# A change to a kernel

A Trainium2 kernel in Tile. Each change is traced through the code before it is run; then its result is given, and at the end why.

## The inputs

From the reference program:

~~~python
kernel_name = 'mk_hybrid_d1_jaxref_r8_c8e238'
~~~

The reference program's inputs, by name, type and shape:

~~~text
L0_attn_a_x: float32 [4, 512, 256]
L0_attn_a_W_Q: float32 [16, 256, 128]
L0_attn_a_W_K: float32 [16, 256, 128]
L0_attn_a_W_V: float32 [16, 256, 128]
L0_attn_a_W_O: float32 [16, 128, 256]
L0_attn_a_b_Q: float32 [16, 128]
L0_attn_a_b_K: float32 [16, 128]
L0_attn_a_b_V: float32 [16, 128]
L0_attn_a_b_O: float32 [256]
L0_attn_b_Wqa: float32 [256, 64]
L0_attn_b_Wqb: float32 [64, 3072]
L0_attn_b_Wkva: float32 [256, 128]
L0_attn_b_Wkvb: float32 [64, 4096]
L0_attn_b_Wout: float32 [2048, 256]
L0_ffn_conv_w: float32 [256, 2]
L0_ffn_Wq: float32 [256, 128]
L0_ffn_Wk: float32 [256, 128]
L0_ffn_Wv: float32 [256, 256]
L0_ffn_Wg: float32 [256, 256]
L0_ffn_router_w: float32 [16, 16, 2]
L0_ffn_Wout: float32 [256, 256]
~~~

## The kernel

This version passes the check below. Parts that the changes do not touch are left out, as marked.

~~~python
import math
from contextlib import ExitStack
import numpy as np
import concourse.bass as bass
import concourse.tile as tile
from concourse import mybir
from concourse._compat import with_exitstack
from concourse.masks import make_causal_mask, make_identity
F32 = mybir.dt.float32
AF = mybir.ActivationFunctionType
ALU = mybir.AluOpType
AX = mybir.AxisListType
PSUM = bass.MemoryType.PSUM
DRAM = bass.MemoryType.DRAM
P = 128
B, S, D = 4, 512, 256
NT = S // P
DC = D // P
H = 16
DH = 128
RANK = 64
NOPE, ROPE, VDIM = 128, 64, 128
QHEAD = NOPE + ROPE
HDK, HDV = 8, 16
DK, DV = 128, 256
NIN = 2 * DK + 2 * DV + H
# ... lines 27 to 29 left out
def network(ctx: ExitStack, tc: tile.TileContext, ins: dict, out: bass.AP):
    nc = tc.nc
    const = ctx.enter_context(tc.tile_pool(name="const", bufs=1))
    xpool = ctx.enter_context(tc.tile_pool(name="x", bufs=1))
    xtpool = ctx.enter_context(tc.tile_pool(name="xT", bufs=4))
    lnpool = ctx.enter_context(tc.tile_pool(name="ln", bufs=2))
    gpool = ctx.enter_context(tc.tile_pool(name="g", bufs=1))
    wpool = ctx.enter_context(tc.tile_pool(name="w", bufs=1))
    small = ctx.enter_context(tc.tile_pool(name="small", bufs=4))
    dram = ctx.enter_context(tc.tile_pool(name="dram", bufs=1, space=DRAM))
    psum = ctx.enter_context(tc.tile_pool(name="psum", bufs=1, space=PSUM))
    def ps_sc():
        return psum.tile([P, 512], F32, tag="sc", name="ps_sc", bufs=3)
    def ps_tp():
        return psum.tile([P, 512], F32, tag="tp", name="ps_tp", bufs=2)
    def ps_mm():
        return psum.tile([P, 512], F32, tag="mm", name="ps_mm", bufs=3)
    ctx.enter_context(tc.manual_schedule())
    x = [
# ... lines 49 to 55 stand in the diff
        slots.update({f"squares{i}": 5 * D, f"turned{i}": 5 * D})
    for i in range(4):
        slots[f"zT{i}"] = 2 * S
    def slot(tag, name, cols=None):
        return wpool.tile([P, slots[tag]], F32, tag=tag, name=name)[:, : cols or slots[tag]]
    def load_x(b):
        for t in range(NT):
            nc.sync.dma_start(x[b][t], ins["x"][b, t * P : (t + 1) * P, :])
    load_x(0)
    ident = const.tile([P, P], F32, name="ident")
# ... lines 66 to 72 stand in the diff
    def run(job):
        for _ in job:
            pass
    class Lane:
        def __init__(self):
# ... lines 78 to 130 stand in the diff
    first_block = [k * NT - k * (k - 1) // 2 for k in range(NT)]
    def attention_full(events, prologue):
        HG = 4
# ... lines 134 to 144 stand in the diff
            nc.sync.dma_start(wv[g], ins["a_wv"][:, :, h * DH : (h + HG) * DH])
        def load_output(g):
            h = HG * g % H
# ... lines 148 to 157 stand in the diff
        load_x(1)
        mask = slot("mask", "mask_a")
        nc.gpsimd.memset(mask[:, : S - P], 0.0)
        nc.gpsimd.tensor_copy(mask[:, S - P :], causal)
        scale = 1.0 / math.sqrt(DH)
        bq = wpool.tile([P, H], F32, name="bq")
        xTs = {}
        def keep(b):
            def take(xT):
                xTs[b] = xT
            return take
        def take_bias(b):
            def take():
# ... lines 171 to 177 stand in the diff
            b = HG * g // H
            if t == 0:
                values[g] = slot(f"v{g % 2}", "v").rearrange("p (t n) -> p t n", t=NT)
            pv = ps_mm()
            for c in range(DC):
                nc.tensor.matmul(
                    pv,
                    lhsT=xTs[b][:, c, t * P : (t + 1) * P],
                    rhs=wv[g][:, c, :],
                    start=(c == 0),
                    stop=(c == DC - 1),
                )
            nc.scalar.copy(values[g][:, t, :], pv)
        def project(u, w):
            b, h = units[u]
            ps = ps_mm()
            for c in range(DC):
                nc.tensor.matmul(
                    ps,
                    lhsT=w[u // 2][:, c, (u % 2) * DH : (u % 2 + 1) * DH],
# ... lines 198 to 201 left out
            if w is wq:
                queries[u] = slot(f"qT{u % 2}", "qT")
# ... lines 204 to 209 left out
        def score(u, t):
# ... lines 211 to 217 left out
            ps = ps_sc()
# ... lines 219 to 228 left out
            nc.scalar.activation(
# ... lines 230 to 233 left out
                scale=-1.0,
                accum_out=total[:, t : t + 1],
            )
        def divide(u):
            pr, _, total = probs[u]
# ... lines 239 to 245 left out
        def turn(u, k):
# ... lines 247 to 255 left out
        def carry(u):
            turned[u] = slot(f"turned{u % 2}", "probsT").rearrange("p (j n b) -> p j n b", j=NQ, b=Q)
            sq = squares.pop(u)
# ... lines 259 to 261 left out
        def mix(u):
# ... lines 263 to 267 left out
            for k in range(NT):
                f, m = first_block[k], NT - k
                nc.tensor.matmul(
                    z[:, :, k:, :],
                    lhsT=v[:, k, j * DH : (j + 1) * DH],
# ... lines 273 to 276 left out
            if u % 2 == 0:
                pair = slot(f"zT{u // 2 % 4}", "zT").rearrange(
                    "p (h t i b) -> p h t i b", h=2, i=NQ, b=Q
                )
                zTs[u], zTs[u + 1] = pair[:, 0], pair[:, 1]
            nc.vector.tensor_scalar(
                zTs[u].rearrange("p t i b -> p i t b"), z, bias[:, 2, h : h + 1], None, ALU.add
            )
        def output(g, t):
            b = HG * g // H
            po = ps_mm()
            for i in range(HG):
                nc.tensor.matmul(
                    po[:, :D],
                    lhsT=zTs[HG * g + i][:, t].rearrange("p i b -> p (i b)"),
                    rhs=wo[g][:, i, :],
                    start=(i == 0),
                    stop=(i == HG - 1),
# ... lines 295 to 317 stand in the diff
                for t in range(3):
                    score(i, t)
            if before:
                for k in range(3):
# ... lines 322 to 370 stand in the diff
            per_head, per_head, [[P, DC], [-HDV, H]], ALU.is_ge, 0.0, base=0, channel_multiplier=1
        )
# ... lines 373 to 392 stand in the diff
                )
        nc.scalar.activation(
            w_in[:, :, NIN - H :],
            ps[:, : DC * H].rearrange("p (d h) -> p d h", d=DC),
            AF.Copy,
# ... lines 398 to 553 stand in the diff
                )
# ... lines 555 to 587 stand in the diff
                for odd in range(2):
                    to = block * 32 + odd * 16
                    at = odd * 32 + block * 16
                    rows = slice(i * RANK + to, i * RANK + to + 16)
                    nc.sync.dma_start(cos[rows], ins["c_cos"][RANK + at : RANK + at + 16])
                    other = (1 - odd) * 32 + block * 16
                    nc.sync.dma_start(sin[rows], ins["c_sin"][RANK + other : RANK + other + 16])
# ... lines 595 to 601 stand in the diff
                    for odd in range(2):
# ... lines 603 to 645 stand in the diff
        def load_first():
            wqa = slot("bo", "wqa").rearrange("p (c i r) -> p c i r", c=DC, i=2)
            for i in range(2):
                nc.sync.dma_start(wqa[:, :, i, :], ins["b_wqa"])
            lw["wqa"] = wqa
        def load_tables():
            cos, sin, wkv = slot("wq0", "cos"), slot("wq1", "sin"), slot("wk0", "wkv")
            nc.sync.dma_start(wkv, tables[:, 2 * S :])
            nc.sync.dma_start(cos, tables[:, :S])
            nc.sync.dma_start(sin, tables[:, S : 2 * S])
            wq = slot("wv0", "wqb")
            nc.sync.dma_start(wq, to_queries)
            lw["cos"], lw["sin"] = (a.rearrange("p (i q) -> p i q", q=32) for a in (cos, sin))
            lw["wkv"] = wkv.rearrange("p (c a i r) -> p c a i r", c=DC, a=2, i=2)
            lw["wq"] = wq.rearrange("r (o p s k) -> r o p s k", o=OCT, p=4, s=2)
        def load_last():
            lw["wvo"] = []
            for o in range(OCT):
                part = slot(f"wo{o}", "wvo")
                nc.sync.dma_start(part, to_output[o])
                lw["wvo"].append(part.rearrange("p (i d) -> p i d", i=4))
        def buffers():
            mask = lw["mask"] = slot("mask", "mask_b")
# ... lines 669 to 689 stand in the diff
            nc.scalar.copy(first[lower], rank[lower])
            nc.scalar.copy(second[upper], rank[upper])
            def rest():
                nc.vector.stream_shuffle(t2, t2, partner)
                nc.gpsimd.tensor_tensor(second[lower], t1[lower], t2[lower], ALU.add)
                nc.gpsimd.tensor_tensor(first[upper], t1[upper], t2[upper], ALU.add)
            return rest
        def compress_queries(b):
            qas[b] = slot("wk1", "qa")
            ps = ps_mm()
            for c in range(DC):
                nc.tensor.matmul(
                    ps,
                    lhsT=lw["wqa"][:, c].rearrange("p i r -> p (i r)"),
# ... lines 704 to 707 left out
            nc.scalar.activation(qas[b], ps, AF.Copy, scale=scale)
        def compress_keys(b):
            pk = [ps_mm() for _ in range(2)]
            for i in range(2):
                for c in range(DC):
                    nc.tensor.matmul(
                        pk[i],
                        lhsT=lw["wkv"][:, c, i].rearrange("p i r -> p (i r)"),
# ... lines 716 to 752 left out
        def score(u, i):
            b, o, s, t = units[u]
            q, kT, probs = queries[b, o][s], keys[b][s], lw["probs"][t]
# ... lines 756 to 761 left out
            ps = ps_sc()[:, :m]
# ... lines 763 to 772 left out
            nc.scalar.activation(
# ... lines 774 to 777 left out
                scale=-1.0,
                accum_out=total[:, i : i + 1],
            )
        def divide(u):
            t = units[u][3]
            probs = lw["probs"][t]
# ... lines 784 to 790 left out
        def turn(u, k):
            t = units[u][3]
            pt = ps_tp()
# ... lines 794 to 799 left out
            to = lw["probsT"][k][:, t % 2, :]
# ... lines 801 to 823 left out
        def output(b, o, t):
# ... lines 825 to 833 left out
            nc.vector.tensor_tensor(x[b][t], x[b][t], po[:, :D], ALU.add)
        def prologue(stage):
            if stage == -2:
                load_first()
            elif stage == -1:
                load_tables()
            elif stage == 0:
                compress_queries(0)
                compress_keys(0)
                buffers()
            elif stage == 1:
                compress_values(0)
                for p in range(2):
                    project(0, 0, p)()
            elif stage == 2:
                for p in range(2, 4):
                    project(0, 0, p)()
        def loop():
            load_last()
            more_buffers()
            for u in range(n + 2):
                octet, j = divmod(u, 8)
                b, jb = divmod(u, per_batch)
# ... lines 857 to 867 stand in the diff
                    divide(u)
                if rest:
# ... lines 870 to 876 stand in the diff
                    for t in range(j - 2, j):
                        output(*octets[octet - 1], t)
                if u >= n:
                    for t in range(2 * (u - n), 2 * (u - n) + 2):
                        output(*octets[-1], t)
                if b + 1 < B:
                    if jb == 9:
                        compress_queries(b + 1)
                    if jb == 10:
# ... lines 886 to 892 stand in the diff
    complete = set()
    def keep_lowrank(b):
        def take(xT):
            lowrank_in[b] = xT
        return take
    def finished(layer, l):
        complete.add((layer, l))
        if layer == 0 and l > 1:
# ... lines 901 to 912 stand in the diff
            work.add(gated_weights(), lowrank_weights())
        if b and b < B and h == 6:
            norms.add(norm(b - 1, then_gated(0, b - 1)))
        if (b, h) == (B - 1, 0):
# ... lines 917 to 924 stand in the diff
            assert (0, 1) in complete
            norms.add(norm(1, keep_lowrank(1)))
        if b and jb == 5:
            norms.add(norm(b - 1, then_gated(1, b - 1, store)))
    def store(b, t):
        nc.sync.dma_start(out[b, t * P : (t + 1) * P, :], x[b][t])
# ... lines 931 to 940 stand in the diff
    theta = f(10000.0) ** (f(-2.0) * j / f(ROPE))
    ang = (np.arange(S, dtype=f)[None, :] * theta[:, None].astype(f)).astype(f)
    c, s = np.cos(ang).astype(f), np.sin(ang).astype(f)
    cos = np.concatenate([np.ones((RANK, S), f), c, c])
    sin = np.concatenate([np.zeros((RANK, S), f), -s, s])
    inv = f(1.0) / f(10000.0) ** (np.arange(0, HDK, 2, dtype=f) / f(HDK))
    ang = (np.arange(1, B, dtype=f)[:, None] * inv[None, :].astype(f)).astype(f)
    rot = np.stack([np.cos(ang), np.sin(ang)]).astype(f)
    return {"c_cos": cos, "c_sin": sin, "c_rot": rot}
def _layout(inp):
    def rows(w):
# ... lines 952 to 954 left out
    def heads(w):
        return w.transpose(1, 0, 2).reshape(D, H * DH)
    wqb = a("L0_attn_b_Wqb").reshape(RANK, H, QHEAD)
    wkvb = a("L0_attn_b_Wkvb").reshape(RANK, H, NOPE + VDIM)
    wkva = a("L0_attn_b_Wkva")
    pe = wkva[:, RANK:]
    even, odd = np.arange(0, ROPE, 2), np.arange(1, ROPE, 2)
    straight, swapped = np.concatenate([even, odd]), np.concatenate([odd, even])
    qpe = wqb[:, :, NOPE:]
# ... lines 964 to 987 left out
def kernel(**inputs):
# ... lines 989 to 992 left out
    arrays, ins = {}, {}
    for name, v in laid.items():
        arrays[f"in_{name}_dram"] = v
        ins[name] = nc.dram_tensor(
# ... lines 997 to 1003 left out
~~~

## The check

Each version is built for the chip and then run in the instruction-level simulator with its race detector on. The run must end, and the outputs must be finite and agree with the reference within bounds. A version can fail by a data race, a semaphore race, a deadlock, NaN or inf, wrong values, a read of memory that it has not written, or a refusal by the build. The simulator fills memory that was never written with NaN and refuses most reads of bytes that still belong to an earlier tile. Tile gives a tile its slot at its first write; tiles of one tag take their slots in the order in which the code first writes them, while other ready work may be reordered; a deadlock over slots is found when the kernel is built.

## Change 1, to the kernel above

~~~diff
--- before.py
+++ after.py
@@ -49,7 +49,7 @@
         [xpool.tile([P, D], F32, tag=f"x{b}_{t}", name=f"x{b}_{t}") for t in range(NT)]
         for b in range(B)
     ]
-    slots = dict(bo=D, mask=S, probs_0=S, probs_2=3 * S, val0=D, val1=D)
+    slots = dict(bo=D, mask=S, probs_0=S, probs_2=3 * S, val0=D, val1=D, turns=2 * S)
     for i in range(2):
         slots.update({f"wq{i}": S, f"wk{i}": S, f"wv{i}": 2 * S, f"wo{i}": 2 * S})
         slots.update({f"qT{i}": S, f"kT{i}": S, f"v{i}": 4 * S, f"probs{i}": 4 * S})
@@ -66,7 +66,7 @@
     make_identity(nc, ident)
     causal = const.tile([P, P], F32, name="causal")
     make_causal_mask(nc, causal, MASK)
-    minus_half = const.tile([P, NT * H], F32, name="minus_half")
+    minus_half = const.tile([P, 8], F32, name="minus_half")
     nc.gpsimd.memset(minus_half, -0.5)
     def new_xT():
         return xtpool.tile([P, DC, S], F32, tag="xT", name="xT")
@@ -78,53 +78,52 @@
             self.jobs = []
         def add(self, *jobs):
             self.jobs.extend(jobs)
-        def step(self, times=1):
-            while times and self.jobs:
+        def step(self):
+            while self.jobs:
                 try:
-                    next(self.jobs[0])
-                    times -= 1
+                    return next(self.jobs[0])
                 except StopIteration:
                     self.jobs.pop(0)
     norms, work = Lane(), Lane()
-    def norm(b, take, per=1, extra=None):
+    def beside(times=1):
+        for _ in range(times):
+            (norms if norms.jobs else work).step()
+    def norm(b, take, extra=None):
         stats = lnpool.tile([P, NT, 6], F32, name="stats")
         mv = lnpool.tile([P, NT, 2], F32, name="mv")
         for t in range(NT):
             nc.vector.bn_stats(stats[:, t, :], x[b][t])
             nc.vector.bn_aggr(mv[:, t, :], stats[:, t, :])
-            if t % per == per - 1:
-                yield
+            yield
         rstd = lnpool.tile([P, NT], F32, name="rstd")
         nc.gpsimd.tensor_scalar(rstd, mv[:, :, 1], EPS, None, ALU.add)
         nc.gpsimd.tensor_tensor(rstd, rstd, minus_half[:, :NT], ALU.pow)
         shift = lnpool.tile([P, NT], F32, name="shift")
         nc.gpsimd.tensor_tensor(shift, mv[:, :, 0], rstd, ALU.mult)
         nc.gpsimd.tensor_scalar(shift, shift, -1.0, 1.0, ALU.mult, ALU.mult)
-        normed = []
-        for t in range(NT):
-            xn = lnpool.tile([P, D], F32, name="xn", bufs=4)
+        yield
+        xT = new_xT()
+        def normalise(t):
+            xn = lnpool.tile([P, D], F32, name="xn")
             nc.gpsimd.tensor_scalar(
                 xn, x[b][t], rstd[:, t : t + 1], shift[:, t : t + 1], ALU.mult, ALU.add
             )
-            normed.append(xn)
-        if extra:
-            extra()
-        yield
-        xT = new_xT()
-        for t in range(NT):
+            return xn
+        def transpose(t, xn):
             pt = ps_tp()
             for c in range(DC):
-                nc.tensor.transpose(
-                    pt[:, c * P : (c + 1) * P], normed[t][:, c * P : (c + 1) * P], ident
-                )
-            src = pt[:, : DC * P].rearrange("p (c s) -> p c s", c=DC)
-            dst = xT[:, :, t * P : (t + 1) * P]
-            if t % 2:
-                nc.scalar.copy(dst, src)
-            else:
-                nc.vector.tensor_copy(dst, src)
+                nc.tensor.transpose(pt[:, c * P : (c + 1) * P], xn[:, c * P : (c + 1) * P], ident)
+            copy = nc.scalar.copy if t % 2 else nc.vector.tensor_copy
+            copy(xT[:, :, t * P : (t + 1) * P], pt[:, : DC * P].rearrange("p (c s) -> p c s", c=DC))
+        for t in range(0, NT, 2):
+            normed = [normalise(t), normalise(t + 1)]
+            if extra and t + 2 == NT:
+                extra()
+            yield
+            for i in range(2):
+                transpose(t + i, normed[i])
+            yield
         take(xT)
-        yield
     Q = 32
     NQ = P // Q
     NB = NT * (NT + 1) // 2
@@ -134,11 +133,11 @@
         units = [(b, h) for b in range(B) for h in range(H)]
         n = len(units)
         wq, wk, wv, wo = {}, {}, {}, {}
-        def load_pair(p):
+        def load_pair(p, w):
             h = 2 * p % H
-            for w, name in ((wq, "wq"), (wk, "wk")):
-                w[p] = slot(f"{name}{p % 2}", name).rearrange("p (c n) -> p c n", c=DC)
-                nc.sync.dma_start(w[p], ins["a_" + name][:, :, h * DH : (h + 2) * DH])
+            name = "wq" if w is wq else "wk"
+            w[p] = slot(f"{name}{p % 2}", name).rearrange("p (c n) -> p c n", c=DC)
+            nc.sync.dma_start(w[p], ins["a_" + name][:, :, h * DH : (h + 2) * DH])
         def load_values(g):
             h = HG * g % H
             wv[g] = slot(f"wv{g % 2}", "wv").rearrange("p (c n) -> p c n", c=DC)
@@ -148,10 +147,11 @@
             wo[g] = slot(f"wo{g % 2}", "wo").rearrange("p (h n) -> p h n", h=HG)
             nc.sync.dma_start(wo[g], ins["a_wo"][:, h : h + HG, :])
         load_values(0)
-        load_pair(0)
+        load_pair(0, wq)
+        load_pair(0, wk)
         bias = wpool.tile([P, 3, H], F32, name="bias")
         nc.sync.dma_start(bias, ins["a_b"])
-        load_pair(1)
+        load_pair(1, wq)
         load_values(1)
         bo = slot("bo", "bo")
         nc.sync.dma_start(bo, ins["a_bo"].partition_broadcast(P))
@@ -171,7 +171,7 @@
                 for t in range(NT):
                     nc.gpsimd.tensor_tensor(x[b][t], x[b][t], bo, ALU.add)
             return take
-        run(norm(0, keep(0), per=NT))
+        run(norm(0, keep(0)))
         nc.vector.tensor_scalar(bq, bias[:, 0, :], scale, None, ALU.mult)
         values, queries, keys, probs, squares, turned, zTs = {}, {}, {}, {}, {}, {}, {}
         def project_values(g, t):
@@ -295,23 +295,26 @@
                 )
             nc.vector.tensor_tensor(x[b][t], x[b][t], po[:, :D], ALU.add)
         groups = n // HG
+        def load(i):
+            b, h = divmod(i, H)
+            if h == 5 and b + 2 < B:
+                load_x(b + 2)
+            pair = (i + 3) // 2
+            if pair < n // 2:
+                load_pair(pair, (wk, wq)[i % 2])
+            if i % HG == 2 and i // HG + 2 < groups:
+                load_values(i // HG + 2)
+            if i % HG == 0 and 0 < i <= n:
+                load_output(i // HG - 1)
         for t in range(NT):
             project_values(0, t)
         project(0, wq)
         project(0, wk)
         take_bias(0)()
         for i in range(n + 3):
-            if i % 2 and (i + 3) // 2 < n // 2:
-                load_pair((i + 3) // 2)
-            if i % HG == 1 and i // HG + 2 < groups:
-                load_values(i // HG + 2)
-            if i % HG == 2 and i // HG < groups:
-                load_output(i // HG)
             b, h = divmod(i, H)
             if h == 0 and b + 1 < B:
                 norms.add(norm(b + 1, keep(b + 1), extra=take_bias(b + 1)))
-            if h == 2 and b + 2 < B:
-                load_x(b + 2)
             events(i, b, h)
             now, before = i < n, 0 < i <= n
             if now:
@@ -322,49 +325,55 @@
                     turn(i - 1, k)
             if i + 1 < n:
                 project(i + 1, wq)
+            beside()
             if now:
                 score(i, 3)
             if before:
                 turn(i - 1, 3)
                 carry(i - 1)
+            load(i)
+            if i >= n - 1:
+                prologue(i - n)
+            beside(2 if b > 1 else 1)
             if i + 1 < n:
                 project(i + 1, wk)
             if now:
                 divide(i)
-            work.step(2 if b >= B - 1 and h >= 12 else 1)
-            if i >= n:
-                prologue(i - n)
+            g, t = divmod(i - 1, HG)
+            if i and g + 1 < groups and t:
+                project_values(g + 1, t)
+            beside()
             if 1 < i < n + 2:
                 mix(i - 2)
-            g, t = divmod(i - 1, HG)
-            if i and g + 1 < groups:
+            if i and g + 1 < groups and not t:
                 project_values(g + 1, t)
+            beside(2 if b > 1 else 1)
             g, t = divmod(i - HG - 2, HG)
             if 0 <= g < groups:
                 for tt in range(t, NT if i == n + 2 else t + 1):
                     output(g, tt)
-            norms.step()
     w_in = const.tile([P, DC, NIN], F32, name="w_in")
     w_out = const.tile([P, DC, D], F32, name="w_out")
     conv = const.tile([P, DC, 2], F32, name="conv")
     rot = const.tile([P, 2, B - 1, HDK // 2], F32, name="rot")
-    gslots = dict(w0=1024, w1=1024, cx=1024, q=NT * DK, gd=NT * (DV + H))
-    gslots.update({f"kv{l}": NT * (DK + DV) for l in range(B)})
-    def wide(tag, name=None, cols=None):
-        return gpool.tile([P, gslots[tag]], F32, tag=tag, name=name or tag)[:, : cols or gslots[tag]]
+    HT = NT // 2
+    gslots = dict(w0=HT * DV, w1=HT * DV, cx=DC * HT * P, q=HT * DK, gd=HT * (DV + H))
+    gslots.update({f"kv{l}": HT * (DK + DV) for l in range(B)})
+    def wide(tag, half, name=None, cols=None):
+        tile_ = gpool.tile([P, gslots[tag]], F32, tag=f"{tag}_{half}", name=name or tag)
+        return tile_[:, : cols or gslots[tag]]
     def gated_weights():
         nc.sync.dma_start(w_in[:, :, : NIN - H], ins["f_in"])
+        nc.sync.dma_start(conv, ins["f_conv"])
+        yield
         nc.sync.dma_start(w_out, ins["f_out"])
-        nc.sync.dma_start(conv, ins["f_conv"])
         nc.sync.dma_start(rot, ins["c_rot"].partition_broadcast(P))
-        wvT = wide("q", "wvT").rearrange("p (c d) -> p c d", c=DC)
-        nc.sync.dma_start(wvT, ins["f_wvT"])
+        wvT = [wide("q", c, "wvT") for c in range(DC)]
+        for c in range(DC):
+            nc.sync.dma_start(wvT[c], ins["f_wvT"][:, c, :])
         rw = gpool.tile([P, DC, 2], F32, name="rw")
         nc.sync.dma_start(rw, ins["f_router"])
         yield
-        yield
-        diff = gpool.tile([P, DC], F32, name="diff")
-        nc.vector.tensor_tensor(diff, rw[:, :, 0], rw[:, :, 1], ALU.subtract)
         per_head = gpool.tile([P, DC, H], F32, name="per_head")
         nc.gpsimd.memset(per_head, 1.0)
         nc.gpsimd.affine_select(
@@ -373,20 +382,23 @@
         nc.gpsimd.affine_select(
             per_head, per_head, [[-P, DC], [HDV, H]], ALU.is_ge, 0.0, base=HDV - 1, channel_multiplier=-1
         )
-        nc.scalar.mul(w_in[:, :, : NIN - H], w_in[:, :, : NIN - H], 0.5)
-        nc.scalar.mul(w_out, w_out, 0.5)
-        yield
+        yield
+        yield
+        diff = gpool.tile([P, DC], F32, name="diff")
+        nc.vector.tensor_tensor(diff, rw[:, :, 0], rw[:, :, 1], ALU.subtract)
         for c in range(DC):
             nc.vector.tensor_scalar(
                 per_head[:, c, :], per_head[:, c, :], diff[:, c : c + 1], None, ALU.mult
             )
-        yield
+        nc.scalar.mul(w_in[:, :, : NIN - H], w_in[:, :, : NIN - H], 0.5)
+        yield
+        nc.scalar.mul(w_out, w_out, 0.5)
         ps = ps_mm()
         for d in range(DC):
             for c in range(DC):
                 nc.tensor.matmul(
                     ps[:, d * H : (d + 1) * H],
-                    lhsT=wvT[:, c, d * P : (d + 1) * P],
+                    lhsT=wvT[c][:, d * P : (d + 1) * P],
                     rhs=per_head[:, c, :],
                     start=(c == 0),
                     stop=(c == DC - 1),
@@ -398,156 +410,195 @@
             scale=0.5,
         )
         yield
+        mean = gpool.tile([P, DC, H], F32, name="mean")
+        for c in range(DC):
+            by_head = w_in[:, c, 2 * DK : 2 * DK + DV].rearrange("p (h d) -> p h d", d=HDV)
+            nc.vector.tensor_reduce(mean[:, c, :], by_head, AX.X, ALU.add)
+            nc.vector.tensor_scalar(mean[:, c, :], mean[:, c, :], 1.0 / HDV, None, ALU.mult)
+            nc.vector.tensor_tensor(
+                by_head, by_head, mean[:, c, :].unsqueeze(2).to_broadcast([P, H, HDV]), ALU.subtract
+            )
+            yield
     history = {}
-    def gated(layer, l, xT, xT_before, after=None):
-        cx = wide("cx").rearrange("p (c s) -> p c s", c=DC)
+    def gated(layer, l, xT, xT_before, half, after, by_power=True):
+        tiles = range(half * HT, (half + 1) * HT)
+        rows = slice(half * HT * P, (half + 1) * HT * P)
+        def little(name, cols, tag=None):
+            return gpool.tile([P, cols], F32, tag=f"{tag or name}_{half}", name=name)
+        cx = wide("cx", half).rearrange("p (c s) -> p c s", c=DC)
         for c in range(DC):
-            nc.vector.tensor_scalar(cx[:, c, :], xT[:, c, :], conv[:, c, 1:2], None, ALU.mult)
-            if l:
+            nc.gpsimd.tensor_scalar(
+                cx[:, c, :], xT[:, c, rows], conv[:, c, 1:2], 1.0, ALU.mult, ALU.mult
+            )
+        yield
+        if l:
+            for c in range(DC):
                 nc.vector.scalar_tensor_tensor(
-                    cx[:, c, :], xT_before[:, c, :], conv[:, c, 0:1], cx[:, c, :], ALU.mult, ALU.add
-                )
-        yield
-        th = wide("w0").rearrange("p (c s) -> p c s", c=DC)
+                    cx[:, c, :], xT_before[:, c, rows], conv[:, c, 0:1], cx[:, c, :], ALU.mult, ALU.add
+                )
+            yield
+        th = wide("w0", half, "th").rearrange("p (c s) -> p c s", c=DC)
         nc.scalar.activation(th, cx, AF.Tanh, scale=0.5)
         yield
         nc.vector.scalar_tensor_tensor(cx, th, 1.0, cx, ALU.add, ALU.mult)
         yield
-        q = wide("q").rearrange("p (t k) -> p t k", t=NT)
-        kv = wide(f"kv{l}", "kv").rearrange("p (t k) -> p t k", t=NT)
-        gd = wide("gd").rearrange("p (t k) -> p t k", t=NT)
-        for t in range(NT):
-            pa, pb = ps_mm(), ps_mm()
-            for ps, lo, hi in ((pa, 0, 512), (pb, 512, NIN)):
+        q = wide("q", half).rearrange("p (t k) -> p t k", t=HT)
+        kv = wide(f"kv{l}", half, "kv").rearrange("p (t k) -> p t k", t=HT)
+        gd = wide("gd", half).rearrange("p (t k) -> p t k", t=HT)
+        for i in range(HT):
+            for lo, hi in ((0, 512), (512, NIN)):
+                ps = ps_mm()
                 for c in range(DC):
                     nc.tensor.matmul(
                         ps[:, : hi - lo],
-                        lhsT=cx[:, c, t * P : (t + 1) * P],
+                        lhsT=cx[:, c, i * P : (i + 1) * P],
                         rhs=w_in[:, c, lo:hi],
                         start=(c == 0),
                         stop=(c == DC - 1),
                     )
-            nc.scalar.copy(q[:, t, :], pa[:, :DK])
-            nc.scalar.copy(kv[:, t, :], pa[:, DK:])
-            nc.scalar.copy(gd[:, t, :], pb[:, : DV + H])
-            if t % 2:
+                if lo:
+                    nc.scalar.copy(gd[:, i, :], ps[:, : DV + H])
+                else:
+                    nc.scalar.copy(q[:, i, :], ps[:, :DK])
+                    nc.scalar.copy(kv[:, i, :], ps[:, DK:])
                 yield
         gate, dl = gd[:, :, :DV], gd[:, :, DV:]
-        thq = wide("w0")[:, : NT * DK].rearrange("p (t k) -> p t k", t=NT)
-        thg = wide("w1").rearrange("p (t v) -> p t v", t=NT)
-        nc.scalar.activation(thq, q, AF.Tanh, scale=0.5)
-        nc.scalar.activation(thg, gate, AF.Tanh, scale=0.5)
+        turn_tmp = wide("cx", half, "turn")
         def rotate(a):
             qk = a.rearrange("p t (a f j) -> p t a f j", f=2, j=HDK // 2)
-            part = [P, NT, H, HDK // 2]
+            part = [P, HT, H, HDK // 2]
             lo, hi = qk[:, :, :, 0, :], qk[:, :, :, 1, :]
             cos, sin = (
                 rot[:, i, l - 1, :].unsqueeze(1).unsqueeze(1).to_broadcast(part) for i in range(2)
             )
-            size = NT * H * HDK // 2
+            size = HT * H * HDK // 2
             tmp = [
-                wide_part.rearrange("p (t a j) -> p t a j", t=NT, a=H)
-                for wide_part in (turn_tmp[:, i * size : (i + 1) * size] for i in range(4))
+                turn_tmp[:, i * size : (i + 1) * size].rearrange("p (t a j) -> p t a j", t=HT, a=H)
+                for i in range(4)
             ]
             for dst, a_, b_ in ((0, lo, cos), (1, hi, sin), (2, hi, cos), (3, lo, sin)):
                 nc.gpsimd.tensor_tensor(tmp[dst], a_, b_, ALU.mult)
+                if dst == 1:
+                    yield
+            yield
             nc.gpsimd.tensor_tensor(lo, tmp[0], tmp[1], ALU.subtract)
             nc.gpsimd.tensor_tensor(hi, tmp[2], tmp[3], ALU.add)
-        turn_tmp = wide("cx", "turn")
+            yield
+        turn_k = rotate(kv[:, :, :DK]) if l else iter(())
+        thq = wide("w0", half, "thq", HT * DK).rearrange("p (t k) -> p t k", t=HT)
+        thg = wide("w1", half, "thg").rearrange("p (t v) -> p t v", t=HT)
+        nc.scalar.activation(thq, q, AF.Tanh, scale=0.5)
+        r = little("r", HT * H, f"r{l}")
+        by_tile = [r[:, i * H : (i + 1) * H] for i in range(HT)]
+        nc.vector.tensor_scalar(r.rearrange("p (t h) -> p t h", t=HT), dl, -(2.0**-25), None, ALU.is_ge)
+        history[layer, l, half] = kv, r
+        gap = little("gap", HT * H)
+        nc.vector.scalar_tensor_tensor(
+            gap.rearrange("p (t h) -> p t h", t=HT), dl, -1.0, dl, ALU.mult, ALU.max
+        )
+        next(turn_k, None)
+        yield
+        nc.scalar.activation(thg, gate, AF.Tanh, scale=0.5)
+        e = gpool.tile([P, B, HT * H], F32, tag=f"e_{half}", name="e")
+        for m in range(l + 1):
+            nc.vector.tensor_tensor(e[:, m], r, history[layer, m, half][1], ALU.is_equal)
+        next(turn_k, None)
+        yield
+        nc.vector.scalar_tensor_tensor(q, thq, 1.0, q, ALU.add, ALU.mult)
+        nc.scalar.activation(gap, gap, AF.Tanh, scale=0.5)
+        next(turn_k, None)
+        yield
+        count = little("count", HT * H)
         if l:
-            rotate(kv[:, :, :DK])
-        r = gpool.tile([P, NT, H], F32, tag=f"r{l}", name="r")
-        nc.vector.tensor_scalar(r, dl, -(2.0**-25), None, ALU.is_ge)
-        history[layer, l] = kv, r
-        e = gpool.tile([P, B, NT, H], F32, tag="e", name="e")
-        for m in range(l + 1):
-            nc.vector.tensor_tensor(e[:, m], r, history[layer, m][1], ALU.is_equal)
-        count = gpool.tile([P, NT, H], F32, tag="count", name="count")
-        if l:
-            nc.vector.tensor_reduce(
-                count, e[:, : l + 1].rearrange("p m t h -> p t h m"), AX.X, ALU.add
-            )
+            nc.vector.tensor_reduce(count, e[:, : l + 1].rearrange("p m h -> p h m"), AX.X, ALU.add)
         else:
             nc.vector.tensor_copy(count, e[:, 0])
-        gap = gpool.tile([P, NT, H], F32, tag="gap", name="gap")
-        nc.vector.scalar_tensor_tensor(gap, dl, -1.0, dl, ALU.mult, ALU.max)
-        yield
-        nc.vector.scalar_tensor_tensor(q, thq, 1.0, q, ALU.add, ALU.mult)
-        nc.vector.scalar_tensor_tensor(gate, thg, 1.0, gate, ALU.add, ALU.mult)
         nc.vector.reciprocal(count, count)
-        nc.scalar.activation(gap, gap, AF.Tanh, scale=0.5)
-        yield
-        if l:
-            rotate(q)
         nc.vector.tensor_scalar(gap, gap, 1.0, HDK**-0.5 / 4, ALU.add, ALU.mult)
         nc.vector.tensor_tensor(gap, gap, count, ALU.mult)
+        turn_q = rotate(q) if l else iter(())
+        next(turn_q, None)
+        yield
+        nc.vector.scalar_tensor_tensor(gate, thg, 1.0, gate, ALU.add, ALU.mult)
+        next(turn_q, None)
+        yield
+        nc.vector.tensor_tensor(
+            e[:, : l + 1], e[:, : l + 1], gap.unsqueeze(1).to_broadcast([P, l + 1, HT * H]), ALU.mult
+        )
+        next(turn_q, None)
+        yield
+        a = gpool.tile([P, B, HT * H], F32, tag=f"a_{half}", name="a")
+        prod = wide("w0", half, "prod").rearrange("p (i t k) -> p i t k", i=2, t=HT)
         for m in range(l + 1):
-            nc.vector.tensor_tensor(e[:, m], e[:, m], gap, ALU.mult)
-        yield
-        a = gpool.tile([P, B, NT, H], F32, tag="a", name="a")
-        prod = wide("w0")[:, : NT * DK].rearrange("p (t k) -> p t k", t=NT)
-        for m in range(l + 1):
-            nc.vector.tensor_tensor(prod, q, history[layer, m][0][:, :, :DK], ALU.mult)
+            nc.vector.tensor_tensor(prod[:, m % 2], q, history[layer, m, half][0][:, :, :DK], ALU.mult)
             nc.vector.tensor_reduce(
-                a[:, m], prod.rearrange("p t (h d) -> p t h d", d=HDK), AX.X, ALU.add
-            )
+                a[:, m], prod[:, m % 2].rearrange("p t (h d) -> p (t h) d", d=HDK), AX.X, ALU.add
+            )
+            yield
         nc.vector.tensor_tensor(a[:, : l + 1], a[:, : l + 1], e[:, : l + 1], ALU.mult)
         yield
-        o = wide("cx", "o").rearrange("p (t v) -> p t v", t=NT)
-        part = [o] + [wide(f"w{i}", "part").rearrange("p (t v) -> p t v", t=NT) for i in range(min(l, 2))]
+        o = wide("cx", half, "o").rearrange("p (t v) -> p t v", t=HT)
+        part = [o] + [
+            wide(f"w{i}", half, "part").rearrange("p (t v) -> p t v", t=HT) for i in range(min(l, 2))
+        ]
         def weigh(engine, to, m):
             engine.tensor_tensor(
                 to.rearrange("p t (h d) -> p t h d", d=HDV),
-                history[layer, m][0][:, :, DK:].rearrange("p t (h d) -> p t h d", d=HDV),
-                a[:, m].unsqueeze(3).to_broadcast([P, NT, H, HDV]),
+                history[layer, m, half][0][:, :, DK:].rearrange("p t (h d) -> p t h d", d=HDV),
+                a[:, m].rearrange("p (t h) -> p t h", t=HT).unsqueeze(3).to_broadcast([P, HT, H, HDV]),
                 ALU.mult,
             )
-        for m in range(min(l, 2) + 1):
-            weigh(nc.gpsimd if m else nc.vector, part[m], m)
-        yield
-        for m in range(1, l + 1):
+        weigh(nc.vector, o, 0)
+        if l:
+            weigh(nc.gpsimd, part[1], 1)
+        yield
+        if l > 1:
+            weigh(nc.gpsimd, part[2], 2)
+        if l:
+            nc.vector.tensor_tensor(o, o, part[1], ALU.add)
+            yield
+        if l > 2:
+            weigh(nc.vector, part[1], 3)
+            yield
+        for m in range(2, l + 1):
             nc.vector.tensor_tensor(o, o, part[(m - 1) % 2 + 1], ALU.add)
-            if m == 1 and l == 3:
-                weigh(nc.vector, part[1], 3)
-        yield
+            yield
         og = o.rearrange("p t (h d) -> p (t h) d", d=HDV)
-        mean = gpool.tile([P, NT * H], F32, tag="mean", name="mean")
-        nc.vector.tensor_reduce(mean, og, AX.X, ALU.add)
-        nc.vector.tensor_scalar(mean, mean, 1.0 / HDV, None, ALU.mult)
-        nc.vector.tensor_tensor(
-            og, og, mean.unsqueeze(2).to_broadcast([P, NT * H, HDV]), ALU.subtract
-        )
-        yield
-        sq = wide("w0").rearrange("p (n d) -> p n d", d=HDV)
+        sq = wide("w0", half, "sq").rearrange("p (n d) -> p n d", d=HDV)
         nc.scalar.activation(sq, og, AF.Square)
         yield
-        var = gpool.tile([P, NT * H], F32, tag="var", name="var")
+        var = little("var", HT * H)
         nc.vector.tensor_reduce(var, sq, AX.X, ALU.add)
         nc.vector.tensor_scalar(var, var, 1.0 / HDV, EPS, ALU.mult, ALU.add)
         yield
-        nc.gpsimd.tensor_tensor(var, var, minus_half, ALU.pow)
+        if by_power:
+            step = 8
+            for n in range(0, HT * H, step):
+                part_ = var[:, n : n + step]
+                nc.gpsimd.tensor_tensor(part_, part_, minus_half[:, :step], ALU.pow)
+                yield
+        else:
+            nc.scalar.activation(var, var, AF.Sqrt)
+            nc.vector.reciprocal(var, var)
         nc.gpsimd.tensor_tensor(o, o, gate, ALU.mult)
         yield
-        nc.vector.tensor_tensor(og, og, var.unsqueeze(2).to_broadcast([P, NT * H, HDV]), ALU.mult)
-        yield
-        oT = wide("w1").rearrange("p (t n) -> p t n", t=NT)
-        for t0 in range(0, NT, 2):
-            pt = ps_tp()
-            for t in range(2):
-                for c in range(DC):
-                    nc.tensor.transpose(
-                        pt[:, (t * DC + c) * P : (t * DC + c + 1) * P],
-                        o[:, t0 + t, c * P : (c + 1) * P],
-                        ident,
-                    )
-            nc.scalar.copy(oT[:, t0 : t0 + 2, :].rearrange("p t n -> p (t n)"), pt)
-        yield
-        for t in range(NT):
+        nc.vector.tensor_tensor(og, og, var.unsqueeze(2).to_broadcast([P, HT * H, HDV]), ALU.mult)
+        yield
+        oT = wide("w1", half, "oT").rearrange("p (t n) -> p t n", t=HT)
+        pt = ps_tp()
+        for i in range(HT):
+            for c in range(DC):
+                nc.tensor.transpose(
+                    pt[:, (i * DC + c) * P : (i * DC + c + 1) * P], o[:, i, c * P : (c + 1) * P], ident
+                )
+        nc.scalar.copy(oT.rearrange("p t n -> p (t n)"), pt)
+        yield
+        for i, t in enumerate(tiles):
             po = ps_mm()
             for c in range(DC):
                 nc.tensor.matmul(
                     po[:, :D],
-                    lhsT=oT[:, t, c * P : (c + 1) * P],
+                    lhsT=oT[:, i, c * P : (c + 1) * P],
                     rhs=w_out[:, c, :],
                     start=(c == 0),
                     stop=(c == DC - 1),
@@ -555,33 +606,44 @@
             nc.vector.tensor_tensor(x[l][t], x[l][t], po[:, :D], ALU.add)
             if after:
                 after(l, t)
-        yield
+            yield
+    def in_turn(*jobs):
+        jobs = list(jobs)
+        while jobs:
+            for job in list(jobs):
+                try:
+                    next(job)
+                    yield
+                except StopIteration:
+                    jobs.remove(job)
     OCT = H // 8
     lower, upper = slice(0, RANK), slice(RANK, P)
     tables = dram.tile([P, 3 * S], F32, name="tables")
     to_queries = dram.tile([P, OCT * S], F32, name="to_queries")
     to_output = [dram.tile([P, 4 * D], F32, name=f"to_output{o}") for o in range(OCT)]
     def lowrank_weights():
-        tab = wide("kv0", "tab")
-        cos, sin = tab[:, :S], tab[:, S : 2 * S]
-        wkv = tab[:, 2 * S :].rearrange("p (c a i r) -> p c a i r", c=DC, a=2, i=2)
-        queries = wide("cx", "wqb")
-        wq = queries.rearrange("r (o p s k) -> r o p s k", o=OCT, p=4, s=2)
+        cos, sin = wide("kv0", 0, "cos", S), wide("kv0", 1, "sin", S)
+        wkv_flat = wide("kv1", 0, "wkv", S)
+        wkv = wkv_flat.rearrange("p (c a i r) -> p c a i r", c=DC, a=2, i=2)
         pe = ins["b_wqpe"].rearrange("r i (o s p) d -> r i o s p d", s=2, p=4)
-        wqT = wide("w0", "wqT").rearrange("p (h r) -> p h r", h=H)
-        nc.sync.dma_start(wqT, ins["b_wqT"])
-        wkT = wide("w1", "wkT").rearrange("p (h r) -> p h r", h=H)
-        nc.sync.dma_start(wkT, ins["b_wkT"])
-        yield
-        wvT = wide("gd", "wvT2", H * RANK).rearrange("p (h r) -> p h r", h=H)
-        nc.sync.dma_start(wvT, ins["b_wvT"])
+        wqT, wkT, wvT, queries, wq = [], [], [], [], []
+        for o in range(OCT):
+            heads = slice(8 * o, 8 * o + 8)
+            for to, tag, name in ((wqT, "w0", "b_wqT"), (wkT, "w1", "b_wkT"), (wvT, "gd", "b_wvT")):
+                to.append(wide(tag, o, name[2:], S).rearrange("p (h r) -> p h r", r=RANK))
+                nc.sync.dma_start(to[o], ins[name][:, heads, :])
+            yield
+            queries.append(wide("cx", o, "wqb"))
+            wq.append(queries[o].rearrange("r (p s k) -> r p s k", p=4, s=2))
         wout = []
-        for i, h0 in enumerate(range(0, H, 6)):
-            h1 = min(H, h0 + 6)
-            part = wide(f"kv{i + 1}", "wout", (h1 - h0) * D).rearrange("p (h d) -> p h d", d=D)
+        places = [("kv1", 1), ("kv2", 0), ("kv2", 1), ("kv3", 0), ("kv3", 1), ("q", 0)]
+        for i, place in enumerate(places):
+            h0, h1 = 3 * i, min(H, 3 * i + 3)
+            part = wide(*place, "wout", (h1 - h0) * D).rearrange("p (h d) -> p h d", d=D)
             nc.sync.dma_start(part, ins["b_wout"][:, h0:h1, :])
             wout += [part[:, h - h0, :] for h in range(h0, h1)]
-        yield
+            if i % 2:
+                yield
         for i in range(2):
             nc.sync.dma_start(wkv[:, :, 0, i, :], ins["b_wkva"][:, :, :RANK])
             for block in range(2):
@@ -595,7 +657,7 @@
                     nc.sync.dma_start(
                         wkv[:, :, 1, i, to : to + 16], ins["b_wkva"][:, :, RANK + at : RANK + at + 16]
                     )
-            yield
+                yield
         for o in range(OCT):
             for i in range(2):
                 for block in range(2):
@@ -603,43 +665,49 @@
                         to = block * 32 + odd * 16
                         at = odd * 32 + block * 16
                         nc.sync.dma_start(
-                            wq[upper, o, :, i, to : to + 16], pe[:, 0, o, 1 - i, :, at : at + 16]
+                            wq[o][upper, :, i, to : to + 16], pe[:, 0, o, 1 - i, :, at : at + 16]
                         )
+                yield
             ps = ps_mm()
             for h in range(8):
                 nc.tensor.matmul(
                     ps[lower, h * RANK : (h + 1) * RANK],
-                    lhsT=wqT[:, o * 8 + h, :],
-                    rhs=wkT[:, o * 8 + h, :],
+                    lhsT=wqT[o][:, h, :],
+                    rhs=wkT[o][:, h, :],
                     start=True,
                     stop=True,
                 )
-            nc.scalar.copy(wq[lower, o], ps[lower, :].rearrange("r (s p k) -> r p s k", s=2, p=4))
-            yield
-        nc.sync.dma_start(tables, tab)
-        yield
-        nc.sync.dma_start(to_queries, queries)
-        outs = [wide(f"w{o}", "wvo") for o in range(OCT)]
+            nc.scalar.copy(wq[o][lower], ps[lower, :].rearrange("r (s p k) -> r p s k", s=2, p=4))
+            yield
+        for i, part in enumerate((cos, sin, wkv_flat)):
+            nc.sync.dma_start(tables[:, i * S : (i + 1) * S], part)
+        yield
+        for o in range(OCT):
+            nc.sync.dma_start(to_queries[:, o * S : (o + 1) * S], queries[o])
+        yield
+        outs = []
         for q in range(H // 4):
+            outs.append(wide(f"w{q // 2}", q % 2, "wvo"))
             ps = ps_mm()
             for j in range(2):
                 for i, half in enumerate((lower, upper)):
+                    h = 4 * q + 2 * i + j
                     nc.tensor.matmul(
                         ps[half, j * D : (j + 1) * D],
-                        lhsT=wvT[:, 4 * q + 2 * i + j, :],
-                        rhs=wout[4 * q + 2 * i + j],
+                        lhsT=wvT[h // 8][:, h % 8, :],
+                        rhs=wout[h],
                         start=True,
                         stop=True,
                     )
-            nc.scalar.copy(outs[q // 2][:, q % 2 * 2 * D : (q % 2 + 1) * 2 * D], ps)
-            yield
-        for o in range(OCT):
-            nc.sync.dma_start(to_output[o], outs[o])
+            nc.scalar.copy(outs[q], ps)
+            yield
+        for q in range(H // 4):
+            nc.sync.dma_start(to_output[q // 2][:, q % 2 * S : (q % 2 + 1) * S], outs[q])
         yield
     def attention_lowrank(xTs, events):
         scale = 1.0 / math.sqrt(QHEAD)
         partner = [(i + 16) % 32 for i in range(32)]
-        lw, qas, keys, vals, queries = {}, {}, {}, {}, {}
+        lw, qas, keys, vals, queries, turns = {}, {}, {}, {}, {}, [0]
         octets = [(b, o) for b in range(B) for o in range(OCT)]
         units = [(b, o, s, t) for b, o in octets for s in range(2) for t in range(NT)]
         n, per_batch = len(units), OCT * 8
@@ -669,21 +737,24 @@
             nc.gpsimd.memset(mask[:, : S - 32], 0.0)
             for h in range(4):
                 nc.gpsimd.tensor_copy(mask[h * 32 : (h + 1) * 32, S - 32 :], causal[:32, :32])
-            lw["probs"] = [
-                slot(tag, f"probs{t}", (t + 1) * S).rearrange("p (i k) -> p i k", i=4)
-                for t, tag in enumerate(("probs_0", "zT0", "probs_2", "probs1"))
-            ]
-            for t in range(NT):
-                for i in range(3):
-                    nc.gpsimd.memset(lw["probs"][t][:, i, t * P + (i + 1) * 32 :], 0.0)
+            lw["probs"] = {}
+            for t in (0, 2, 3):
+                probs_of(t)
+        def probs_of(t):
+            tag = ("probs_0", "zT0", "probs_2", "probs1")[t]
+            lw["probs"][t] = slot(tag, f"probs{t}", (t + 1) * S).rearrange("p (i k) -> p i k", i=4)
+            for i in range(3):
+                nc.gpsimd.memset(lw["probs"][t][:, i, t * P + (i + 1) * 32 :], 0.0)
         def more_buffers():
+            probs_of(1)
             lw["probsT"] = [
                 slot(tag, f"probsT{k}", 2 * S).rearrange("p (b q) -> p b q", b=2)
                 for k, tag in enumerate(("squares0", "squares1", "turned0", "turned1"))
             ]
         def rotated(first, second, ps):
             rank, straight = (p.rearrange("p (i q) -> p i q", q=32) for p in ps)
-            both = slot("wv1", "turns")
+            both = slot(("wv1", "turns")[turns[0] % 2], "turns")
+            turns[0] += 1
             t1, t2 = (both[:, i * S : (i + 1) * S].rearrange("p (i q) -> p i q", q=32) for i in range(2))
             nc.vector.tensor_tensor(t1, straight, lw["cos"], ALU.mult)
             nc.vector.tensor_tensor(t2, straight, lw["sin"], ALU.mult)
@@ -857,11 +928,14 @@
                 last = u - 2
                 blocks = units[last][3] + 1 if last >= 0 else 0
                 events(u, b, jb)
+                per_slot = 1 if 0 < b < B - 1 else 2
                 for i in range(4):
                     if u < n:
                         score(u, i)
                     if i < blocks:
                         turn(last, i)
+                    if i:
+                        beside(per_slot)
                 pairs = {4: [0], 5: [1], 6: [2, 3]}.get(j, []) if octet + 1 < len(octets) else []
                 rest = project(*octets[octet + 1], pairs[0]) if pairs else None
                 if u < n:
@@ -870,7 +944,7 @@
                     rest()
                 for p in pairs[1:]:
                     project(*octets[octet + 1], p)()
-                work.step(2 if b in (0, B - 1) else 1)
+                beside(per_slot)
                 if blocks and blocks % 2 == 0:
                     values(last)
                 if octet and j in (2, 4) and u < n:
@@ -886,7 +960,6 @@
                         compress_keys(b + 1)
                     if jb == 11:
                         compress_values(b + 1)
-                norms.step(2)
         return prologue, loop
     gated_in = [{}, {}]
     lowrank_in = {}
@@ -901,12 +974,14 @@
             norms.add(norm(l, keep_lowrank(l)))
         return
         yield
-    def then_gated(layer, l, after=None):
+    def then_gated(layer, l, after=None, by_power=True):
         def take(xT):
             gated_in[layer][l] = xT
-            work.add(
-                gated(layer, l, xT, gated_in[layer].get(l - 1), after), finished(layer, l)
-            )
+            halves = [
+                gated(layer, l, xT, gated_in[layer].get(l - 1), half, after, by_power)
+                for half in range(2)
+            ]
+            work.add(in_turn(*halves), finished(layer, l))
         return take
     def during_full(i, b, h):
         if (b, h) == (0, 1):
@@ -917,8 +992,6 @@
             assert (0, 0) in complete
             norms.add(norm(0, keep_lowrank(0)))
             prologue(-2)
-        if (b, h) == (B - 1, H - 1):
-            prologue(-1)
     def during_lowrank(u, b, jb):
         if u == 0:
             norms.add(norm(B - 1, then_gated(0, B - 1)))
@@ -931,10 +1004,11 @@
     prologue, loop = attention_lowrank(lowrank_in, during_lowrank)
     attention_full(during_full, prologue)
     loop()
-    norms.step(1000)
-    work.step(1000)
-    run(norm(B - 1, then_gated(1, B - 1, store)))
-    work.step(1000)
+    while norms.jobs or work.jobs:
+        beside()
+    run(norm(B - 1, then_gated(1, B - 1, store, by_power=False)))
+    while work.jobs:
+        beside()
 def _constants():
     f = np.float32
     j = np.arange(ROPE // 2, dtype=f)
~~~

### Trace

1. Hunks in order.
- `slots` gains `turns=2 * S`; `minus_half` shrinks to [P, 8].
- `Lane.step` does one yield; `beside()` steps `norms` first, else `work`.
- `norm` has more yields; `xn` falls from 4 buffers to 2.
- `load_pair(p, w)` and a new `load(i)` move weight loads; `load_output` goes to `i % HG == 0`; `project_values` straddles `mix`.
- `gslots` are halved, with tags `{tag}_{half}`; `gated_weights` centres the V columns of `w_in`; `gated` runs per half, joined by `in_turn`.
- `lowrank_weights` uses half tiles; `probs_of(1)` (tag `zT0`) moves to `more_buffers`; `rotated` alternates `wv1`/`turns`.
- `during_full` loses `prologue(-1)`; the tail uses Sqrt.

2. Does `load` overwrite a weight still to be read? `pair = (i + 3) // 2`, `w = (wk, wq)[i % 2]`. i=0 loads wk pair 1, first used by `project(2, wk)` at i=1. i=1 loads wq pair 2 into `wq0`, last read by `project(1, wq)` at i=0. i=2 loads wk pair 2 for i=3. In general wk pair p arrives at i=2p-2 and wq pair p at i=2p-3, while the old pair's last projection is at i=2p-4. Pair 31 arrives at 59 and 60. Each old reader is emitted earlier.

3. Values: group 2 goes into `wv0` at i=2, after `project_values(0, t)`. `wo[g]` arrives at i=4g+4, while `output(g, 0)` runs at 4g+6 and the slot's previous group ended at 4g+1. `values[g+1]` is first written at i=4g+1, and `mix(4g-1)`, the last reader of group g-1, is at the same i. The new split emits t=0 after `mix(i - 2)`.

4. Does `prologue(-1)` at i=63 still meet live slots? wq pair 31 is last read at i=62, wk0 earlier, wv0 earlier. At i=64, `turn(63, k)` and `carry(63)` precede `prologue(0)`, so `probs1` has no later printed reader. `zT0` holds units 56 and 57, read by `output(14, t)` at i=62..65; its memset now stands in `more_buffers`, after i=66.

5. Lane counts, since two asserts depend on them. A norm costs 9 yields plus one spent step when it empties the lane. Full attention gives 4 steps per i for b<2, then 6. `gated_weights` yields 8 and `lowrank_weights` 2+3+4+6+2+4+1=22. Work starts at i=2, so 30 steps end near i=9, well before `load_tables`.
`gated(0,0)` yields 27 per half, 54. It is added at i=24; i=25..31 give 28, i=32..33 give 2 after norm(3), i=34..37 give 24. `finished(0,0)` runs after norm(1), about i=39, before the assert at i=48.
`gated(0,1)` yields 60: 2 at i=39, 48 through i=47, 2 at i=49, the rest by i=51. `assert (0, 1)` at u=0 holds.

6. Can the four `xT` slots jam, now that norms always go ahead of work? At i=39: full2 (to i=46), gated00, full3, gated01 make four. At i=48 full2 is gone. At i=54: full3, gated01, lowrank0, gated02, with gated00's `xT_before` reads emitted at i=40. `gated(0,2)` yields 64 and ends in i=66, so lowrank2 is queued ahead of norm(3) and norm(1). Then lowrank2, gated02, gated03 and lowrank1 are needed; lowrank0's compress calls were at i=64 and 65. Four again, no fifth. The three norms take about 25 steps at 8 per u, finished by u=3; `compress_queries(1)` is at u=9.

7. Later: `gated(0,3)`, 70 steps, ends near u=12; lowrank3 is made while lowrank1 is spent or about to be. `norm(0)` at u=21 follows the last `output` of batch 0 at u=20. Rates of 4 and then 8 finish `gated(1,0)` near u=37, `gated(1,1)` by 52, `gated(1,2)` by 63. No jam appears.

8. Half-tile shapes: w0, w1 and cx have 512 columns, q 256, gd 544, kv 768. `wkv` needs 512, each `wqT` half 8*64=512, `wout` 3*256=768, the last place `q_0` one head, 256. `prod` needs 2*2*128=512. `turn_tmp` needs 4 parts of 2*16*4=128, 512. `tables` is stored as cos, sin, wkv, the order `load_tables` reads.

9. Tag order inside one half. cx, turn, o share `cx`: `rotate` yields three times and each of `turn_k` and `turn_q` gets three `next` calls, so the final subtract and add are emitted before `prod` and before o is written. w0 goes th, thq, prod, part, sq; w1 goes thg, part, oT; each earlier tile's last read is emitted first. For l=3, `part[1]` is rewritten by `weigh(nc.vector, part[1], 3)` after its add, and m=3 adds `part[1]`, m=2 adds `part[2]`. `r` is keyed by `r{l}_{half}`, kept through the layer.

10. Is dropping the mean step from o sound? o is a per-head sum of weights times v, and v is linear in `w_in` columns 256..511. Subtracting the head mean from these columns centres o. The router columns come from separately loaded `wvT`. The pow is done in four [P, 8] pieces covering 32 columns. The Sqrt branch then takes a VectorE reciprocal, the route the Trainium skill's ScalarE page recommends.

11. `xn` with two buffers: `normalise(2)` follows both transposes of the first pair. `extra()` adds `bo` only after the last two reads of x. GpSimd's new operands (xT, cx, history, o) are all SBUF; the Trainium skill's PSUM page bars it only from PSUM.

12. Space, bytes per partition, padded to 32: const 9504, x 16384, xT 16384, ln 2432, w 29952*4+256=120064, gpool wide 43264 and small tags 4160. The sum is 212192. The Trainium skill's SBUF page gives about 208 KiB usable, about 212,800. About 600 remain for `small`, whose tiles are in left-out lines; a [P, NT] tag with 4 buffers takes 128, so four fit. The printed lines give no overflow, though the margin is thin.

13. Forecast: no fault was met. The riskiest access is the fifth-looking `xT` for lowrank1, closed by `compress_queries(0)` and `compress_keys(0)` in stage 0 and `compress_values(0)` in stage 1. The residual doubt is space in the unseen `small` tiles. A pass is expected.

Verdict before the run: it passes the check (chance of passing: 78 in 100).

### Result

The version passed the check. It also gave the right result on a Trainium2 chip.

## Why change 1 passed

A near version deadlocked:

~~~text
DeadlockException: Deadlock detected!
Tile probs1_6086 (needed by I-6092, InstMemset from kernel.py::746) is waiting for a slot of tag 'zT0' of pool 'w' (bufs=1); all of that tag's slots are held by zT_5570.
Tile wvo_6256 (needed by I-6257, InstDMACopy from kernel.py::733) is waiting for a slot of tag 'wo0' of pool 'w' (bufs=1); all of that tag's slots are held by wo_5746.
If the tiles on a line above must be live at the same time, raise bufs= for their tag or give some of them another tag.
  line 1072, in kernel: with tile.TileContext(nc) as tc:
~~~

From that version to this one:

~~~diff
--- before.py
+++ after.py
@@ -738,12 +738,14 @@
             for h in range(4):
                 nc.gpsimd.tensor_copy(mask[h * 32 : (h + 1) * 32, S - 32 :], causal[:32, :32])
-            lw["probs"] = [
-                slot(tag, f"probs{t}", (t + 1) * S).rearrange("p (i k) -> p i k", i=4)
-                for t, tag in enumerate(("probs_0", "zT0", "probs_2", "probs1"))
-            ]
-            for t in range(NT):
-                for i in range(3):
-                    nc.gpsimd.memset(lw["probs"][t][:, i, t * P + (i + 1) * 32 :], 0.0)
+            lw["probs"] = {}
+            for t in (0, 2, 3):
+                probs_of(t)
+        def probs_of(t):
+            tag = ("probs_0", "zT0", "probs_2", "probs1")[t]
+            lw["probs"][t] = slot(tag, f"probs{t}", (t + 1) * S).rearrange("p (i k) -> p i k", i=4)
+            for i in range(3):
+                nc.gpsimd.memset(lw["probs"][t][:, i, t * P + (i + 1) * 32 :], 0.0)
         def more_buffers():
+            probs_of(1)
             lw["probsT"] = [
                 slot(tag, f"probsT{k}", 2 * S).rearrange("p (b q) -> p b q", b=2)
~~~

At stage 0, i=64, `buffers()` now fills only `for t in (0, 2, 3)`; `probs_of(1)`, whose tag is `zT0`, stands in `more_buffers`. That runs from `loop()`, after `attention_full` ends at i=66.

`zT0` holds units 56 and 57, read by `output(14, t)` at i=62..65. In the near version the `probs1` memset is emitted at i=64, before `output(14, 2)` and `output(14, 3)`. The message says that memset waits for `zT0`, held by `zT_5570`; `wo0`, held by `wo_5746`, is likely a consequence.

The message does not name the cycle. Likely: between the memset and `output(14, 3)` stand steps 52 to 62 of `gated(0,2)`. They include GpSimd's `ALU.pow` and `nc.gpsimd.tensor_tensor(o, o, gate, ALU.mult)`, queued behind the memset, and TensorE transposes of that o, queued ahead of `output(14, 3)`. GpSimd then waits for TensorE and TensorE for GpSimd. `tc.manual_schedule()` in the kernel gives each engine's order; the message gives the slot.

The earlier passing kernel had the same memset, but emitted one `norms.step()` and one `work.step` between it and `output(14, 3)`; this change puts eleven `beside` steps there.

The trace in hindsight. Step 4 decided it: it placed the `zT0` readers at i=62..65 and the memset after i=66. It did not trace the cycle avoided, and step 13 ranks the `xT` slots as the riskiest instead.

Step 5 is false in "`finished(0,0)` runs after norm(1), about i=39". It omits two work steps at i=24; 2+28+2+24=56 are available by i=37, and the 55th finishes the job, before norm(1) is added at i=38. The assert still holds.

Step 10 is false in "the route the Trainium skill's ScalarE page recommends": that page gives VectorE's reciprocal followed by a `Sqrt` ACTIVATE; the code takes `AF.Sqrt` first.

Step 11 is false in calling `history` and `o` new operands of GpSimd: the earlier kernel already gave it both, in `weigh(nc.gpsimd if m else nc.vector, part[m], m)` and `nc.gpsimd.tensor_tensor(o, o, gate, ALU.mult)`. All four are in SBUF, so its conclusion holds.

Step 12 rested on left-out `small` tiles; the pass settles that they fit.

To carry over. When a change moves interleaved work between an early write into a reused slot and the old tile's last reader, list what each in-order engine is given in between, and check that no reader-side instruction needs work queued behind that write.
